# A change to a kernel

A Trainium2 kernel in raw Bass. Each change is traced through the code before it is run; then its result is given, and at the end why.

## The inputs

The reference program's inputs, by name, type and shape:

~~~text
L0_attn_x: float32 [8, 256, 128]
L0_attn_W_in: float32 [256, 128]
L0_attn_W_conv: float32 [128, 1, 4]
L0_attn_b_conv: float32 [128]
L0_attn_W_xproj: float32 [32, 128]
L0_attn_W_dt: float32 [128, 128]
L0_attn_b_dt: float32 [128]
L0_attn_A_log: float32 [128, 16]
L0_attn_ln_gamma: float32 [128]
L0_attn_ln_beta: float32 [128]
L0_attn_W_out: float32 [128, 128]
L0_attn_b_out: float32 [128]
L0_ffn_gate_w: float32 [8, 128]
L0_ffn_gate_up_w: float32 [8, 1024, 128]
L0_ffn_down_w: float32 [8, 128, 512]
~~~

## The kernel

This version passes the check below. Parts that the changes do not touch are left out, as marked.

~~~python
from contextlib import ExitStack
import concourse.bass as bass
from concourse import mybir
ALU = mybir.AluOpType
ACT = mybir.ActivationFunctionType
AX = mybir.AxisListType
F32 = mybir.dt.float32
F32R = mybir.dt.float32r
BF16 = mybir.dt.bfloat16
I32 = mybir.dt.int32
I16 = mybir.dt.int16
U32 = mybir.dt.uint32
P = 128
B, L, D = 8, 256, 128
T = B * L
C = T // P
GROUPS, GC = 4, C // 4
GT = GC * P
E, F, TOPK = 8, 512, 2
# ... lines 20 to 30 stand in the diff
TAPS = 4
PAD = TAPS
# ... lines 33 to 38 left out
Y_AFTER = 3
Y_BANK = (0, 1, 7, 6)
# ... lines 41 to 54 stand in the diff
K_BLOCK = K_TILE + C
K_P = K_BLOCK + J
K_SEL = K_P + 1
K_COLS = K_SEL + 2 * N
V_BCONV, V_BDT, V_GAMMA, V_BETA, V_CONV = 0, 1, 2, 3, 4
V_ALOG = V_CONV + TAPS
V_COLS = V_ALOG + N
M_INX, M_INZ, M_DT, M_OUT, M_BOUT, M_BC = 0, D, 2 * D, 3 * D, 4 * D, 5 * D
# ... lines 63 to 81 stand in the diff
            return ctx.enter_context(nc.sbuf_tensor(name, shape, dt))
        def sem(name):
            return ctx.enter_context(nc.semaphore(name))
        xn_dram = [nc.dram_tensor(f"xn_rows_{l}", (T, D), F32).ap() for l in range(2)]
        y_dram = [nc.dram_tensor(f"expert_rows_{l}", (TOPK * T, D), F32).ap() for l in range(2)]
        ps = ctx.enter_context(nc.psum_tensor("ps", [P, 8, 512], F32))
        consts = sb("consts", [P, K_COLS])
        vectors = sb("vectors", [P, V_COLS])
        mats = sb("mats", [P, M_COLS])
        ident = consts[:, K_IDENT:K_IDENT + P]
        tri_b = sb("tri_b", [P, P], BF16)
# ... lines 93 to 102 stand in the diff
        conv_w = sb("conv_w", [P, TAPS, P])
        out_g = sb("out_g", [P, P])
        out_w = sb("out_w", [P, P])
        out_c = sb("out_c", [P, P])
        beta_b = sb("beta_b", [P, P])
# ... lines 108 to 126 left out
        ldiff = sb("ldiff", [P, C])
        e2 = sb("e2", [P, C])
# ... lines 129 to 134 left out
        slot = sb("slot", [P, C, E])
# ... lines 136 to 151 left out
        le_end = sb("le_end", [P, NT, E])
# ... lines 153 to 173 stand in the diff
        soft = shared[:, 0:4 * GT]
        c_row = shared[:, 4 * GT:8 * GT].rearrange("p (r t) -> p r t", r=4)
        bc = sb("bc", [P, T], BF16)
        bc_rest = hidden[0:2 * 2 * N, 2, :]
# ... lines 178 to 188 stand in the diff
        xnT_padded = sem("xnT_padded")
        var_ready, rstd_ready, shift_ready = sem("var_ready"), sem("rstd_ready"), sem("shift_ready")
        xn_ready, xn_last_ready = sem("xn_ready"), sem("xn_last_ready")
        xn_turned, xnT_ready = sem("xn_turned"), sem("xnT_ready")
        xn_stored = [sem(f"xn_stored_{g}") for g in range(GROUPS)]
        lgT_ready, lgT_copied = sem("lgT_ready"), sem("lgT_copied")
        logits_ready, ldiff_ready, e2_ready = sem("logits_ready"), sem("ldiff_ready"), sem("e2_ready")
        picked_ready, prefix_ready = sem("picked_ready"), sem("prefix_ready")
        onehot_ready, onehot_used = sem("onehot_ready"), sem("onehot_used")
        index_ready = sem("index_ready")
        gathered = [sem(f"gathered_{r}") for r in range(RING)]
        scattered = [sem(f"scattered_{r}") for r in range(RING)]
# ... lines 201 to 208 stand in the diff
        xz_done, silu_done, gate_ready = sem("xz_done"), sem("silu_done"), sem("gate_ready")
        proj_done, abs_done, exp_done, log_done = sem("proj_done"), sem("abs_done"), sem("exp_done"), sem("log_done")
        pos_done = sem("pos_done")
        dg_ready, bc_hi_done, bc_rest_done, bc_mid_done, bc_ready = (
            sem("dg_ready"), sem("bc_hi_done"), sem("bc_rest_done"), sem("bc_mid_done"), sem("bc_ready"))
        cb_added, decay_padded, delta_ready = sem("cb_added"), sem("decay_padded"), sem("delta_ready")
        pool_delta_ready, pool_dg_ready = sem("pool_delta_ready"), sem("pool_dg_ready")
        b_spread, c_spread, c_copied, decay_ready = sem("b_spread"), sem("c_spread"), sem("c_copied"), sem("decay_ready")
        bx_ready, h_ready, hc_ready, hc_summed = sem("bx_ready"), sem("h_ready"), sem("hc_ready"), sem("hc_summed")
        yT_ready, y_turned, out_done, out_added = sem("yT_ready"), sem("y_turned"), sem("out_done"), sem("out_added")
        out_scaled_s = sem("out_scaled")
        yvar_ready, yrstd_ready = sem("yvar_ready"), sem("yrstd_ready")
        stored = sem("stored")
# ... lines 222 to 225 left out
        def y_bank(q):
            if isinstance(q, int):
                return ps[:, 7 - q % 2, :]
# ... lines 229 to 247 stand in the diff
            for g in range(GROUPS):
                sp.dma_start(x[:, grp(g), :], x_in[:, grp(g), :]).then_inc(x_loaded[g], 16)
                if g == 0:
# ... lines 251 to 258 stand in the diff
                for g in range(GROUPS):
# ... lines 260 to 275 stand in the diff
            for g in range(GROUPS):
                sp.wait_ge(x_moved, GROUPS + g + 1)
                sp.dma_start(out[:, grp(g), :], x[:, grp(g), :]).then_inc(stored, 16)
            sp.wait_ge(stored, 16 * GROUPS)
        @block.gpsimd
        def _(pool):
# ... lines 282 to 289 left out
            pool.memset(xnT[:, :, 0:PAD], 0.0).then_inc(xnT_padded, 1)
# ... lines 291 to 299 left out
            def ffn(l):
                t0 = l * NT
                def get(t):
                    r = t % RING
                    if t >= RING:
                        pool.wait_ge(x_turned, t0 + t - RING + 1)
                    pool.indirect_dma_start(
                        out=xg[:, r, :], out_offset=None, in_=xn_dram[l],
                        in_offset=bass.IndirectOffsetOnAxis(ap=get_i[:, t:t + 1].bitcast(U32), axis=0),
                        bounds_check=T - 1, oob_is_err=False).then_inc(gathered[r], 16)
                def put(t):
                    pool.wait_ge(y_ready, t0 + t + 1)
                    pool.indirect_dma_start(
                        out=y_dram[l], in_=ysb[:, t % RING, :], in_offset=None,
                        out_offset=bass.IndirectOffsetOnAxis(ap=put_i[:, t:t + 1].bitcast(U32), axis=0),
                        bounds_check=TOPK * T - 1, oob_is_err=False).then_inc(scattered[t % RING], 16)
                pool.wait_ge(index_ready, l + 1)
                for g in range(GROUPS):
# ... lines 318 to 330 stand in the diff
                                   spread(half_w[:, 1, grp(g)], 2, [P, GC, D]), ALU.mult).then_inc(y_scaled[1], 1)
            def mamba():
# ... lines 333 to 340 left out
                pool.wait_ge(setup_copied, 3)
                pool.wait_ge(xn_ready, 2 * GROUPS)
                pool.tensor_tensor(x[:], x[:], spread(out_c[:], 1, [P, C, D]), ALU.add).then_inc(cb_added, 1)
                pool.wait_ge(cb_added, 1)
                for q in range(DVE_DELTAS, GROUPS):
                    cols = slice(q * GT, (q + 1) * GT)
# ... lines 347 to 351 left out
                    pool.tensor_tensor(gate[:, cols], gate[:, cols], delta[:, cols], ALU.mult).then_inc(pool_dg_ready, 1)
                    pool.wait_ge(pool_dg_ready, q - DVE_DELTAS + 1)
                def step(k, n, ring_new):
                    pool.wait_ge(h_ready, k + 1)
                    pool.wait_ge(c_copied, k + 1)
                    if not ring_new:
                        pool.wait_ge(hc_summed, k - 3)
                    pool.tensor_tensor(hc[:, n % 4, :], hs[:, n % 4, :], c_row[:, n % 4, :],
                                       ALU.mult).then_inc(hc_ready, 1)
                for n in range(N):
                    step(n, n, n < 4)
# ... lines 363 to 372 stand in the diff
                rsqrt_y(g)
# ... lines 374 to 379 left out
        def _(act):
# ... lines 381 to 392 left out
            def copy_logits(g):
# ... lines 394 to 396 left out
                nc.scalar.copy(lgT[:, g % 2, :], ps[0:E, LGT_BANK, :]).then_inc(lgT_copied, 1)
# ... lines 398 to 404 left out
            def scale_experts(l, g):
# ... lines 406 to 408 left out
                                             scale=half_w[:, 0, g * GC + c:g * GC + c + 1])
# ... lines 410 to 461 stand in the diff
                    if q >= 2:
# ... lines 463 to 465 left out
                def split_bc(q):
                    cols = slice(q * GT, (q + 1) * GT)
                    act.wait_ge(proj_done, q + 1)
                    if q < GROUPS - 1:
                        nc.scalar.copy(bc[0:BCR, cols], ps[0:BCR, BC_BANK[q], :]).then_inc(bc_hi_done, 1)
                    nc.scalar.activation(soft[:, cols], ps[:, DT_BANK[q], :], ACT.Abs,
                                         bias=vectors[:, V_BDT:V_BDT + 1]).then_inc(abs_done, 1)
                    if q < GROUPS - 1:
                        act.wait_ge(bc_rest_done, q + 1)
                        nc.scalar.copy(bc[0:2 * 2 * N, cols], bc_rest).then_inc(bc_mid_done, 1)
                def exp_minus(cols, groups):
                    act.wait_ge(abs_done, groups)
                    nc.scalar.activation(soft[:, cols], soft[:, cols], ACT.Exp, scale=-1.0).then_inc(exp_done, 1)
# ... lines 479 to 496 left out
                for q in range(GROUPS):
                    cols = slice(q * GT, (q + 1) * GT)
# ... lines 499 to 503 left out
                def copy_c(k, n, first, ring_new):
# ... lines 505 to 509 left out
                    nc.scalar.copy(c_row[:, n % 4, :], ps[:, 2 + n % 2, :]).then_inc(c_copied, 1)
# ... lines 511 to 523 left out
                for n in range(N):
# ... lines 525 to 546 stand in the diff
                scale_output(g)
            for g in range(ACT_GROUPS):
                normalise(g)
            for g in range(GROUPS):
                copy_turned(2, g)
# ... lines 552 to 557 stand in the diff
        @block.tensor
        def _(pe):
            def keep_clock(n, bank=SPARE_BANK):
                for _ in range(n):
                    pe.matmul(ps[:, bank, :], ones_b[:], spread(ones_b[:], 1, [P, F // P, P]), start=True, stop=True)
            def turn_group(s, g):
                wait_normalised(pe, s, g)
                if g >= 2:
                    pe.wait_ge(xnT_ready, s * GROUPS + g - 1)
# ... lines 567 to 579 stand in the diff
                    at = 2 * g + c // 2, PAD + (c % 2) * P
                    m = pe.matmul(ps[:, LOGITS_BANK[g], (g * GC + c) * E:(g * GC + c + 1) * E],
                                  xnT[:, at[0], at[1]:at[1] + P], mats[:, M_GATE:M_GATE + E],
# ... lines 583 to 590 left out
            def logits_back(g):
                pe.wait_ge(lgT_copied, g + 1)
                for c in range(GC):
# ... lines 594 to 600 stand in the diff
                pe.matmul(ps[:, 3, 0:w], tri_b[:], flat, start=True, stop=False)
# ... lines 602 to 607 stand in the diff
                        j = g * JP + i
# ... lines 609 to 681 stand in the diff
                        pe.wait_ge(gate_ready, q - 1)
                    pe.wait_ge(xnT_ready, GROUPS + q + 1)
                    for k in range(TAPS):
                        start = PAD - TAPS + 1 + k
# ... lines 686 to 689 left out
                def through_w_dt(q):
                    cols = slice(q * GT, (q + 1) * GT)
# ... lines 692 to 769 left out
                for j in range(GROUPS + 2):
                    if j < GROUPS:
                        turn_group(2, j)
                    if 1 <= j < GROUPS + 1:
# ... lines 774 to 780 stand in the diff
                if g < GROUPS:
                    turn_group(0, g)
# ... lines 783 to 798 stand in the diff
            order = [0]
# ... lines 800 to 803 left out
            def statistics(rows, g, ready_sem, var=var_e):
# ... lines 805 to 810 left out
                dve.tensor_scalar(var[:, grp(g)], mv[:, grp(g), 1], EPS, None, ALU.add).then_inc(ready_sem, 1)
# ... lines 812 to 825 left out
            def route(l):
# ... lines 827 to 874 left out
                                      ALU.is_equal).then_inc(onehot_ready, 1)
# ... lines 876 to 882 stand in the diff
                dve.tensor_scalar(half_w[:, 0], den[:], 0.5, None, ALU.mult)
                chain(dve.tensor_tensor(half_w[:, 1], den[:], e2[:], ALU.mult))
                chain(dve.tensor_scalar(half_w[:, 1], half_w[:, 1], 0.5, None, ALU.mult))
                dve.wait_ge(onehot_used, (l + 1) * GROUPS)
                chain(dve.tensor_copy(ids[:], ps[:, 4, 0:NT]))
                chain(dve.scalar_tensor_tensor(out=put_f[:], in0=ids[:], scalar=float(P), in1=ps[:, 4, NT:2 * NT],
                                               op0=ALU.mult, op1=ALU.add))
                chain(dve.tensor_scalar(put_i[:], put_f[:], float((J + 1) * P), None, ALU.add))
# ... lines 891 to 934 stand in the diff
                    i = dve.tensor_tensor(x[:, grp(g), :], x[:, grp(g), :], ybuf[g][:, k], ALU.add)
# ... lines 936 to 939 left out
            def mamba():
                def gate_product(q):
                    dve.wait_ge(silu_done, q + 1)
                    dve.tensor_tensor(gate[:, q * GT:(q + 1) * GT], ps[:, Z_BANK + q % 2, :], silu[:, q % 2, :],
                                      ALU.mult).then_inc(gate_ready, 1)
                def split_bc(q):
                    cols = slice(q * GT, (q + 1) * GT)
# ... lines 947 to 985 left out
                def add_delta(q):
                    cols = slice(q * GT, (q + 1) * GT)
                    dve.wait_ge(log_done, q + 1)
                    dve.tensor_tensor(delta[:, cols], delta[:, cols], soft[:, cols], ALU.add).then_inc(delta_ready, 1)
                def gate_delta(q):
                    cols = slice(q * GT, (q + 1) * GT)
# ... lines 992 to 1060 left out
            dve.wait_ge(consts_in_s, 16)
# ... lines 1062 to 1068 left out
            normalise(0, GROUPS - 1)
# ... lines 1070 to 1089 stand in the diff
            ffn(1)
            for g in range(GROUPS):
                add_experts(1, g)
_INS = ["x_rows", "experts", "consts", "vectors", "mats"]
# ... lines 1094 to 1132 left out
~~~

## The check

Each version is built for the chip and then run in the instruction-level simulator with its race detector on. The run must end, and the outputs must be finite and agree with the reference within bounds. A version can fail by a data race, a semaphore race, a deadlock, NaN or inf, wrong values, a read of memory that it has not written, or a refusal by the build. The simulator fills memory that was never written with NaN and refuses most reads of bytes that still belong to an earlier tile.

## Change 1, to the kernel above

~~~diff
--- before.py
+++ after.py
@@ -20,11 +20,15 @@
 FC = F // P
 J = TOPK * C
 NT = (T * TOPK - E) // P + E
-RING = 3
+RING = 6
 UNROLL = 6
 HEAD = 8
 LOOPS = (NT - 1 - HEAD) // UNROLL
+TURN_AHEAD, TURN_H_AFTER, DOWN_AFTER = 2, 1, 2
+PUT_AFTER = RING + TURN_AHEAD + DOWN_AFTER
+PER_SLOT = tuple(len(range(r, NT, RING)) for r in range(RING))
 HALVES = slice(0, F // 2), slice(F // 2, F)
+GATE_AND_UP = slice(0, F), slice(F, 2 * F)
 GU = 2 * F
 WCOLS = GU + FC * D
 N = 16
@@ -41,14 +45,13 @@
 TURN_BANK = (0, 0, 0)
 LGT_BANK = 7
 LOGITS_BANK = (2, 2, 4, 4)
-ARRIVALS = 4
-DVE_EXPERTS = (0, 2, 7)
-POOL_EXPERTS = tuple(e for e in range(E) if e not in DVE_EXPERTS)
+EARLY_EXPERTS = 5
 ACT_GROUPS = 2
 DVE_DELTAS = 3
-H_BANK = (3, 6, 7)
-RESULT_BANK = (4, 5)
-SPARE_BANK = 5
+X_BANK, GATE_BANK, UP_BANK, HT_BANK, RESULT_BANK = 0, (1, 3), (2, 6), 7, (4, 5)
+SETUP_BANK = 5, 6, 7
+SPLIT_BANK = 5, 6
+SPARE_BANK = 1
 B_LAG, C_LAG = 5, 4
 K_IOTA, K_TRI, K_CENTRE, K_IDENT = 0, P, 2 * P, 3 * P
 K_TILE = 4 * P
@@ -63,19 +66,19 @@
 M_GATE = M_BC + BCR
 M_COLS = M_GATE + E
 assert GU == 2 * FC * D
-assert HEAD + LOOPS * UNROLL == NT - 1 and UNROLL % RING == 0 and UNROLL % 2 == 0
+assert HEAD + LOOPS * UNROLL == NT - 1 and UNROLL % RING == 0 and UNROLL % 6 == 0
 def past(value):
     return not isinstance(value, int) or value > 0
 def tile_steps(engine, step):
-    def peeled(i):
-        step(i, i % RING, i % 2, lambda k: (i + k) // RING)
-    for i in range(1, HEAD):
-        peeled(i)
+    for i in range(HEAD):
+        step(i, i % UNROLL, lambda k: (i + k) // RING)
     with engine.Fori(0, LOOPS) as m:
         for u in range(UNROLL):
-            step(m * UNROLL + (HEAD + u), (HEAD + u) % RING, (HEAD + u) % 2,
+            step(m * UNROLL + (HEAD + u), (HEAD + u) % UNROLL,
                  lambda k: m * (UNROLL // RING) + (HEAD + u + k) // RING)
-    peeled(NT - 1)
+    step(NT - 1, (NT - 1) % UNROLL, lambda k: (NT - 1 + k) // RING)
+def within(t):
+    return not isinstance(t, int) or t < NT
 def macaron_block(nc, x_in, experts_in, consts_in, vectors_in, mats_in, out):
     with ExitStack() as ctx:
         def sb(name, shape, dt=F32):
@@ -93,10 +96,11 @@
         ones_b = sb("ones_b", [P, P], BF16)
         sel_b = sb("sel_b", [P, 2 * N], BF16)
         ones_f = sb("ones_f", [P, E])
-        staging = sb("staging", [P, 2, WCOLS])
         w_hi = sb("w_hi", [P, E, GU], F32R)
         w_lo = sb("w_lo", [P, E, GU], F32R)
-        w_down = sb("w_down", [P, E, FC, 2, D], F32R)
+        w_down = sb("w_down", [P, E, FC * D])
+        minus_ident = sb("minus_ident", [P, P], F32R)
+        ring_space = sb("ring_space", [P, 6 * GT])
         neg_half = sb("neg_half", [P, C])
         table_use = sb("table_use", [P, 4])
         conv_rows = sb("conv_rows", [P, TAPS, P])
@@ -153,21 +157,16 @@
         exp_f = sb("exp_f", [P, NT])
         weights_i = sb("weights_i", [P, NT], I32)
         xg = sb("xg", [P, RING, D])
-        xT_hi = sb("xT_hi", [P, RING, P], F32R)
-        xT_lo = sb("xT_lo", [P, RING, P], F32R)
-        hidden = sb("hidden", [P, WCOLS // F, F])
-        gelu, hact = hidden[:, 0, :], hidden[:, 1, :]
-        hT_hi = sb("hT_hi", [P, RING, F], F32R)
-        hT_lo = sb("hT_lo", [P, RING, F], F32R)
+        xT_hi = sb("xT_hi", [P, 3, P], F32R)
+        xT_lo = sb("xT_lo", [P, 3, P], F32R)
+        hidden = sb("hidden", [P, 4, F])
+        gelu, hact = hidden[:, 0:2], hidden[:, 2:4]
+        hT = sb("hT", [P, 3, F])
         ysb = sb("ysb", [P, RING, D])
         ids = sb("ids", [P, NT])
         gate = sb("gate", [P, T])
-        ring_space = staging[:].rearrange("p a b -> p (a b)")
-        ya = ring_space[:, 0:2 * D].rearrange("p (h d) -> p h d", h=2)
         ybuf = [rows.rearrange("p (k c d) -> p k c d", k=TOPK, c=GC) for rows in
                 [ring_space[:, i * TOPK * GT:(i + 1) * TOPK * GT] for i in range(3)] + [gate[:, 0:TOPK * GT]]]
-        arrival = [staging[:, 0, :], staging[:, 1, :], gate[:, 0:WCOLS],
-                   hidden[:].rearrange("p r f -> p (r f)")]
         delta = xn[:].rearrange("p c d -> p (c d)")
         hc = shared[:, 0:4 * GT].rearrange("p (r t) -> p r t", r=4)
         silu = shared[:, 4 * GT:6 * GT].rearrange("p (r t) -> p r t", r=2)
@@ -178,11 +177,12 @@
         rings = ring_space[:, 0:6 * GT].rearrange("p (r t) -> p r t", r=6)
         lgT = shared[0:E, 4 * GT:6 * GT].rearrange("p (r t) -> p r t", r=2)
         out_scaled = shared[:, 0:4 * GT].rearrange("p (q t) -> p q t", q=GROUPS)
-        bx, hs = [rings[:, 0], rings[:, 1], gelu, hact], rings[:, 2:6]
+        bx, hs = [rings[:, 0], rings[:, 1], gelu[:, 0], gelu[:, 1]], rings[:, 2:6]
         consts_in_s, vectors_in_s, mats_in_s = sem("consts_loaded"), sem("vectors_loaded"), sem("mats_loaded")
         x_loaded = [sem(f"x_loaded_{g}") for g in range(GROUPS)]
-        w_loaded = [sem(f"w_loaded_{i}") for i in range(ARRIVALS)]
-        w_hi_done, w_lo_by_dve, w_lo_by_pool = sem("w_hi_done"), sem("w_lo_by_dve"), sem("w_lo_by_pool")
+        w_loaded, down_loaded = [sem(f"w_loaded_{e}") for e in range(E)], sem("down_loaded")
+        w_hi_done, w_rest_made, w_lo_done = sem("w_hi_done"), sem("w_rest_made"), sem("w_lo_done")
+        minus_ident_ready = sem("minus_ident_ready")
         dve_order, act_order, pool_order = sem("dve_order"), sem("act_order"), sem("pool_order")
         consts_ready = sem("consts_ready")
         setup_mm, setup_copied = sem("setup_mm"), sem("setup_copied")
@@ -201,8 +201,8 @@
         x_turned, xT_hi_done, xT_ready = sem("x_turned"), sem("xT_hi_done"), sem("xT_ready")
         gate_done, gelu_done = sem("gate_done"), sem("gelu_done")
         up_done, hact_done = sem("up_done"), sem("hact_done")
-        h_turned, hT_hi_done, hT_ready = sem("h_turned"), sem("hT_hi_done"), sem("hT_ready")
-        down_done, ya_done, y_ready = sem("down_done"), sem("ya_done"), sem("y_ready")
+        h_turned, hT_ready = sem("h_turned"), sem("hT_ready")
+        down_done, y_ready = sem("down_done"), sem("y_ready")
         y_loaded = [sem(f"y_loaded_{g}") for g in range(GROUPS)]
         y_scaled = [sem("y_scaled_by_act"), sem("y_scaled_by_pool")]
         x_moved = sem("x_moved")
@@ -229,19 +229,11 @@
             return ps[:, bass.ds(q + 5, 1), :].rearrange("p o t -> p (o t)")
         def grp(g):
             return slice(g * GC, (g + 1) * GC)
-        def result(half, cols):
-            return ps[:, RESULT_BANK[half], cols]
         def wait_normalised(engine, s, g):
             if s == 2 and g >= ACT_GROUPS:
                 engine.wait_ge(xn_last_ready, g - ACT_GROUPS + 1)
             else:
                 engine.wait_ge(xn_ready, s * GROUPS + g + 1)
-        def w_rest(engine, e, done):
-            engine.wait_ge(w_hi_done, e + 1)
-            come = arrival[e % ARRIVALS]
-            engine.tensor_tensor(w_lo[:, e, :], come[:, 0:GU], w_hi[:, e, :].bitcast(F32), ALU.subtract)
-            engine.tensor_tensor(w_down[:, e, :, 1, :], come[:, GU:WCOLS].rearrange("p (f d) -> p f d", f=FC),
-                                 w_down[:, e, :, 0, :].bitcast(F32), ALU.subtract).then_inc(done, 1)
         block = ctx.enter_context(nc.Block())
         @block.sync
         def _(sp):
@@ -251,8 +243,8 @@
                     sp.dma_start(consts[:], consts_in).then_inc(consts_in_s, 16)
             sp.dma_start(mats[:], mats_in).then_inc(mats_in_s, 16)
             sp.dma_start(vectors[:], vectors_in).then_inc(vectors_in_s, 16)
-            for e in range(ARRIVALS):
-                sp.dma_start(arrival[e], experts_in[:, e, :]).then_inc(w_loaded[e], 16)
+            for e in range(EARLY_EXPERTS):
+                sp.dma_start(w_lo[:, e, :].bitcast(F32), experts_in[:, e, 0:GU]).then_inc(w_loaded[e], 16)
             for l in range(2):
                 rows = xn_dram[l].rearrange("(c p) d -> p c d", p=P)
                 y_rows = y_dram[l].rearrange("(k c p) d -> p k c d", k=TOPK, p=P)
@@ -260,16 +252,11 @@
                     wait_normalised(sp, 2 * l, g)
                     sp.dma_start(rows[:, grp(g), :], xn[:, grp(g), :]).then_inc(xn_stored[g], 16)
                 if l == 0:
-                    for e in range(ARRIVALS, E):
-                        before = e - ARRIVALS
-                        sp.wait_ge(w_hi_done, before + 1)
-                        if before in DVE_EXPERTS:
-                            sp.wait_ge(w_lo_by_dve, DVE_EXPERTS.index(before) + 1)
-                        else:
-                            sp.wait_ge(w_lo_by_pool, POOL_EXPERTS.index(before) + 1)
-                        sp.dma_start(arrival[e % ARRIVALS], experts_in[:, e, :]).then_inc(w_loaded[e % ARRIVALS], 16)
+                    for e in range(EARLY_EXPERTS, E):
+                        sp.dma_start(w_lo[:, e, :].bitcast(F32), experts_in[:, e, 0:GU]).then_inc(w_loaded[e], 16)
+                    sp.dma_start(w_down[:], experts_in[:, :, GU:WCOLS]).then_inc(down_loaded, 16)
                 for r in range(RING):
-                    sp.wait_ge(scattered[r], 16 * (l + 1) * (NT // RING))
+                    sp.wait_ge(scattered[r], 16 * (l + 1) * PER_SLOT[r])
                 for g in range(GROUPS):
                     for k in range(TOPK):
                         sp.dma_start(ybuf[g][:, k], y_rows[:, k, grp(g), :]).then_inc(y_loaded[g], 16)
@@ -318,13 +305,11 @@
                     pool.wait_ge(xn_stored[g], 16 * (l + 1))
                 for t in range(RING):
                     get(t)
-                for t in range(RING, NT + RING):
+                for t in range(RING, NT + PUT_AFTER):
                     if t < NT:
                         get(t)
-                    if t >= 2 * RING:
-                        put(t - 2 * RING)
-                for t in range(NT - RING, NT):
-                    put(t)
+                    if t >= PUT_AFTER:
+                        put(t - PUT_AFTER)
             def scale_experts(l, g):
                 pool.wait_ge(y_loaded[g], 16 * TOPK * (l + 1))
                 pool.tensor_tensor(ybuf[g][:, 1], ybuf[g][:, 1],
@@ -363,10 +348,10 @@
                 with pool.Fori(1, GROUPS) as q:
                     for n in range(N):
                         step(q * N + n, n, False)
+            pool.wait_ge(consts_in_s, 16)
+            pool.tensor_scalar(minus_ident[:], ident, -1.0, None, ALU.mult).then_inc(minus_ident_ready, 1)
             for g in range(GROUPS):
                 rsqrt(0, g)
-            for e in POOL_EXPERTS:
-                w_rest(pool, e, w_lo_by_pool)
             ffn(0)
             mamba()
             for g in range(GROUPS):
@@ -410,52 +395,39 @@
                 i.then_inc(y_scaled[0], 1)
             def load_table(function, i):
                 nc.scalar.activation(table_use[:, i:i + 1], consts[:, 0:1], function)
-            def split_weights(e):
-                act.wait_ge(w_loaded[e % ARRIVALS], 16 * (e // ARRIVALS + 1))
-                come = arrival[e % ARRIVALS]
-                nc.scalar.copy(w_hi[:, e, :], come[:, 0:GU])
-                nc.scalar.copy(w_down[:, e, :, 0, :], come[:, GU:WCOLS].rearrange("p (f d) -> p f d", f=FC)
-                               ).then_inc(w_hi_done, 1)
+            def second_weight(l):
+                act.wait_ge(ldiff_ready, l + 1)
+                nc.scalar.activation(e2[:], ldiff[:], ACT.Exp).then_inc(e2_ready, 1)
             def ffn(l):
                 t0 = l * NT
-                act.wait_ge(ldiff_ready, l + 1)
-                nc.scalar.activation(e2[:], ldiff[:], ACT.Exp).then_inc(e2_ready, 1)
-                load_table(ACT.Gelu, 2 + l)
-                def x_hi(t, r):
+                def x_hi(t, slot):
                     act.wait_ge(x_turned, t0 + t + 1)
-                    if past(t0 + t - RING + 1):
-                        act.wait_ge(up_done, t0 + t - RING + 1)
-                    nc.scalar.copy(xT_hi[:, r, :], ps[:, 0, 0:P]).then_inc(xT_hi_done, 1)
-                def act_gelu(t):
+                    if past(t0 + t - 2):
+                        act.wait_ge(up_done, t0 + t - 2)
+                    nc.scalar.copy(xT_hi[:, slot % 3, :], ps[:, X_BANK, 0:P]).then_inc(xT_hi_done, 1)
+                def act_gelu(t, slot):
                     act.wait_ge(gate_done, t0 + t + 1)
-                    if past(t0 + t):
-                        act.wait_ge(hact_done, 2 * (t0 + t))
+                    if past(t0 + t - 1):
+                        act.wait_ge(hact_done, 2 * (t0 + t - 1))
                     for half in HALVES:
-                        nc.scalar.activation(gelu[:, half], ps[:, 1, half], ACT.Gelu).then_inc(gelu_done, 1)
-                def h_hi(t, r):
+                        nc.scalar.activation(gelu[:, slot % 2, half], ps[:, GATE_BANK[slot % 2], half], ACT.Gelu
+                                             ).then_inc(gelu_done, 1)
+                def hT_copy(t, slot):
                     act.wait_ge(h_turned, t0 + t + 1)
-                    if past(t0 + t - RING + 1):
-                        act.wait_ge(down_done, t0 + t - RING + 1)
-                    nc.scalar.copy(hT_hi[:, r, :], ps[:, H_BANK[r], :]).then_inc(hT_hi_done, 1)
-                def y_first(t, half):
-                    act.wait_ge(down_done, t0 + t + 1)
-                    if past(t0 + t - 1):
-                        act.wait_ge(y_ready, t0 + t - 1)
-                    nc.scalar.copy(ya[:, half], result(half, slice(0, D))).then_inc(ya_done, 1)
-                def step(i, r, half, rounds):
-                    if not (isinstance(i, int) and i == NT - 1):
-                        x_hi(i + 1, (r + 1) % RING)
-                    act_gelu(i)
-                    h_hi(i - 1, (r - 1) % RING)
-                    if not (isinstance(i, int) and i == 1):
-                        y_first(i - 2, half)
-                x_hi(0, 0)
-                act_gelu(0)
-                x_hi(1, 1)
+                    if past(t0 + t - 2):
+                        act.wait_ge(down_done, t0 + t - 2)
+                    nc.scalar.copy(hT[:, slot % 3, :], ps[:, HT_BANK, :]).then_inc(hT_ready, 1)
+                def step(i, slot, rounds):
+                    act_gelu(i, slot)
+                    if past(i - TURN_H_AFTER + 1):
+                        hT_copy(i - TURN_H_AFTER, slot - TURN_H_AFTER)
+                    if within(i + TURN_AHEAD):
+                        x_hi(i + TURN_AHEAD, slot + TURN_AHEAD)
+                for t in range(TURN_AHEAD):
+                    x_hi(t, t)
                 tile_steps(act, step)
-                h_hi(NT - 1, (NT - 1) % RING)
-                y_first(NT - 2, (NT - 2) % 2)
-                y_first(NT - 1, (NT - 1) % 2)
+                for t in range(NT - TURN_H_AFTER, NT):
+                    hT_copy(t, t % UNROLL)
             def mamba():
                 def input_silu(q):
                     act.wait_ge(xz_done, q + 1)
@@ -525,22 +497,34 @@
                     copy_c((GROUPS - 1) * N + n, n, False, False)
                     if n + 1 < N:
                         decay(GROUPS - 1, n + 1)
+            def hi_part(e):
+                act.wait_ge(w_loaded[e], 16)
+                nc.scalar.copy(w_hi[:, e, :], w_lo[:, e, :].bitcast(F32)).then_inc(w_hi_done, 1)
+            def lo_part(e):
+                for i, half in enumerate(GATE_AND_UP):
+                    act.wait_ge(w_rest_made, 2 * e + i + 1)
+                    nc.scalar.copy(w_lo[:, e, half], ps[:, SPLIT_BANK[i], :]).then_inc(w_lo_done, 1)
             for g in range(GROUPS):
                 copy_turned(0, g)
-                if g:
-                    split_weights(g - 1)
-            for e in range(GROUPS - 1, E):
-                split_weights(e)
-            act.wait_ge(setup_mm, 1)
-            nc.scalar.copy(conv_w[:].rearrange("p a b -> p (a b)"), ps[:, 5, :]).then_inc(setup_copied, 1)
-            act.wait_ge(setup_mm, 2)
-            nc.scalar.copy(out_w[:], ps[:, 6, 0:P]).then_inc(setup_copied, 1)
+            for e in range(E):
+                hi_part(e)
+                if e:
+                    lo_part(e - 1)
+                if e == E - 2:
+                    second_weight(0)
+            lo_part(E - 1)
+            act.wait_ge(vectors_in_s, 16)
             nc.scalar.activation(neg_a[:], vectors[:, V_ALOG:V_ALOG + N], ACT.Exp).then_inc(act_order, 1)
             order[0] += 1
             act.wait_ge(act_order, order[0])
             nc.scalar.mul(neg_a[:], neg_a[:], -1.0).then_inc(act_order, 1)
             order[0] += 1
             act.wait_ge(act_order, order[0])
+            load_table(ACT.Gelu, 2)
+            act.wait_ge(setup_mm, 1)
+            nc.scalar.copy(conv_w[:].rearrange("p a b -> p (a b)"), ps[:, SETUP_BANK[0], :]).then_inc(setup_copied, 1)
+            act.wait_ge(setup_mm, 2)
+            nc.scalar.copy(out_w[:], ps[:, SETUP_BANK[1], 0:P]).then_inc(setup_copied, 1)
             ffn(0)
             mamba()
             for g in range(GROUPS):
@@ -552,6 +536,8 @@
                 if g:
                     copy_logits(g - 1)
             copy_logits(GROUPS - 1)
+            second_weight(1)
+            load_table(ACT.Gelu, 3)
             ffn(1)
             for g in range(GROUPS):
                 scale_experts(1, g)
@@ -567,13 +553,17 @@
                 for c in range(GC):
                     t = pe.transpose(ps[:, TURN_BANK[s] + g % 2, c * P:(c + 1) * P], xn[:, g * GC + c, :], ident)
                 t.then_inc(xn_turned, 1)
-            gu_hi, gu_lo = (w[:].rearrange("p e w -> p (e w)") for w in (w_hi, w_lo))
-            dn_hi_lo = w_down[:].rearrange("p e f s d -> p (e f s d)")
-            def split_product(acc, x_hi, x_lo, first, expert):
-                cols = bass.ds(expert, F)
-                pe.matmul(acc, x_hi, gu_hi[:, first:][:, cols], start=True, stop=False)
-                pe.matmul(acc, x_hi, gu_lo[:, first:][:, cols], start=False, stop=False)
-                return pe.matmul(acc, x_lo, gu_hi[:, first:][:, cols], start=False, stop=True)
+            flat_hi, flat_lo, flat_down = (w[:].rearrange("p e w -> p (e w)") for w in (w_hi, w_lo, w_down))
+            def split_weights(e):
+                pe.wait_ge(w_hi_done, e + 1)
+                if e == 0:
+                    pe.wait_ge(minus_ident_ready, 1)
+                for i, half in enumerate(GATE_AND_UP):
+                    if e:
+                        pe.wait_ge(w_lo_done, 2 * (e - 1) + i + 1)
+                    pe.matmul(ps[:, SPLIT_BANK[i], :], ident, w_lo[:, e, half].bitcast(F32), start=True, stop=False)
+                    pe.matmul(ps[:, SPLIT_BANK[i], :], minus_ident[:], w_hi[:, e, half],
+                              start=False, stop=True).then_inc(w_rest_made, 1)
             def logits(g):
                 pe.wait_ge(xnT_ready, g + 1)
                 for c in range(GC):
@@ -594,7 +584,7 @@
                     m = pe.transpose(ps[:, LOGITS_BANK[g], (g * GC + c) * E:(g * GC + c + 1) * E],
                                      lgT[:, g % 2, c * P:(c + 1) * P], ident[0:E, 0:E])
                 m.then_inc(logits_ready, 1)
-            def route(l):
+            def prefix(l):
                 pe.wait_ge(picked_ready, l + 1)
                 flat = picked[:].rearrange("p c e -> p (c e)")
                 w = (C + 1) * E
@@ -602,6 +592,7 @@
                 for s in range(1, C + 1):
                     m = pe.matmul(ps[:, 3, s * E:w], ones_b[:], flat[:, 0:w - s * E], start=False, stop=(s == C))
                 m.then_inc(prefix_ready, 1)
+            def onehot(l):
                 for g in range(GROUPS):
                     pe.wait_ge(onehot_ready, l * GROUPS + g + 1)
                     for i in range(JP):
@@ -609,73 +600,84 @@
                         m = pe.matmul(ps[:, 4, 0:2 * NT], in_row[:, g % 2, :, i],
                                       ids_rhs[:, :, g, :, i], start=(j == 0), stop=(j == J - 1))
                     m.then_inc(onehot_used, 1)
+            def setup():
+                pe.wait_ge(consts_ready, 1)
+                for k in range(TAPS):
+                    m = pe.transpose(ps[:, SETUP_BANK[0], k * P:(k + 1) * P], conv_rows[:, k, :], ident)
+                m.then_inc(setup_mm, 1)
+                pe.matmul(ps[:, SETUP_BANK[1], 0:P], consts[:, K_CENTRE:K_CENTRE + P], out_g[:],
+                          start=True, stop=True).then_inc(setup_mm, 1)
+                pe.matmul(ps[:, SETUP_BANK[2], 0:P], beta_b[:], mats[:, M_OUT:M_OUT + D],
+                          start=True, stop=True).then_inc(setup_mm, 1)
             def ffn(l):
                 t0 = l * NT
-                def turn_x(t, r, n):
-                    pe.wait_ge(gathered[r], (l * (NT // RING) + n + 1) * 16)
+                def turn_x(t, slot, n):
+                    r = slot % RING
+                    pe.wait_ge(gathered[r], (l * PER_SLOT[r] + n + 1) * 16)
                     if past(t0 + t):
                         pe.wait_ge(xT_ready, t0 + t)
-                    pe.transpose(ps[:, 0, 0:P], xg[:, r, :], ident).then_inc(x_turned, 1)
-                def gate_p(t, r, expert):
+                    pe.transpose(ps[:, X_BANK, 0:P], xg[:, r, :], ident).then_inc(x_turned, 1)
+                def split_product(acc, slot, expert, first):
+                    hi, lo = (w[:, bass.ds(expert + first, F)] for w in (flat_hi, flat_lo))
+                    pe.matmul(acc, xT_hi[:, slot % 3, :], hi, start=True, stop=False)
+                    pe.matmul(acc, xT_hi[:, slot % 3, :], lo, start=False, stop=False)
+                    return pe.matmul(acc, xT_lo[:, slot % 3, :], hi, start=False, stop=True)
+                def gate_up(t, slot):
+                    expert = weights_at(slot, GU)
                     pe.wait_ge(xT_ready, t0 + t + 1)
+                    if past(t0 + t - 1):
+                        pe.wait_ge(gelu_done, 2 * (t0 + t - 1))
+                    split_product(ps[:, GATE_BANK[slot % 2], :], slot, expert, 0).then_inc(gate_done, 1)
+                    if past(t0 + t - 1):
+                        pe.wait_ge(hact_done, 2 * (t0 + t - 1))
+                    split_product(ps[:, UP_BANK[slot % 2], :], slot, expert, F).then_inc(up_done, 1)
+                def turn_h(t, slot):
                     if past(t0 + t):
-                        pe.wait_ge(gelu_done, 2 * (t0 + t))
-                    split_product(ps[:, 1, :], xT_hi[:, r, :], xT_lo[:, r, :], 0, expert).then_inc(gate_done, 1)
-                def up_p(t, r, expert):
-                    if past(t0 + t):
-                        pe.wait_ge(hact_done, 2 * (t0 + t))
-                    split_product(ps[:, 2, :], xT_hi[:, r, :], xT_lo[:, r, :], F, expert).then_inc(up_done, 1)
-                def turn_h(t, r):
-                    if past(t0 + t - RING + 1):
-                        pe.wait_ge(hT_ready, t0 + t - RING + 1)
+                        pe.wait_ge(hT_ready, t0 + t)
                     for f in range(FC):
                         if f % 2 == 0:
                             pe.wait_ge(hact_done, 2 * (t0 + t) + f // 2 + 1)
-                        m = pe.transpose(ps[:, H_BANK[r], f * P:(f + 1) * P], hact[:, f * P:(f + 1) * P], ident)
+                        m = pe.transpose(ps[:, HT_BANK, f * P:(f + 1) * P], hact[:, slot % 2, f * P:(f + 1) * P], ident)
                     m.then_inc(h_turned, 1)
-                def down_p(t, r, half):
-                    expert = weights_at(r)
+                def down(t, slot):
+                    expert = weights_at(slot, FC * D)
                     pe.wait_ge(hT_ready, t0 + t + 1)
                     if past(t0 + t - 1):
                         pe.wait_ge(y_ready, t0 + t - 1)
                     for f in range(FC):
-                        w = dn_hi_lo[:, 2 * f * D:]
-                        pe.matmul(result(half, slice(0, 2 * D)), hT_hi[:, r, f * P:(f + 1) * P], w[:, bass.ds(expert, 2 * D)],
-                                  start=(f == 0), stop=False, skip_group_check=True)
-                        m = pe.matmul(result(half, slice(0, D)), hT_lo[:, r, f * P:(f + 1) * P], w[:, bass.ds(expert, D)],
-                                      start=False, stop=(f == FC - 1), skip_group_check=True)
+                        m = pe.matmul(ps[:, RESULT_BANK[slot % 2], 0:D], hT[:, slot % 3, f * P:(f + 1) * P],
+                                      flat_down[:, bass.ds(expert + f * D, D)], start=(f == 0), stop=(f == FC - 1))
                     m.then_inc(down_done, 1)
-                def read_expert(t, r):
-                    pe.reg_load(weights_reg[r], weights_i[0:1, bass.ds(t, 1)])
-                def weights_at(r):
-                    return pe.snap(weights_reg[r], min_val=0, max_val=(E - 1) * GU)
+                def read_expert(t, slot):
+                    pe.reg_load(weights_reg[slot % UNROLL], weights_i[0:1, bass.ds(t, 1)])
+                def weights_at(slot, width):
+                    return pe.snap(weights_reg[slot % UNROLL], min_val=0, max_val=E - 1) * width
                 pe.wait_ge(index_ready, l + 1)
                 keep_clock(6)
-                pe.wait_ge(w_lo_by_dve, len(DVE_EXPERTS))
-                pe.wait_ge(w_lo_by_pool, len(POOL_EXPERTS))
+                if l == 0:
+                    setup()
                 read_expert(0, 0)
-                read_expert(1, 1)
-                turn_x(0, 0, 0)
-                first = weights_at(0)
-                gate_p(0, 0, first)
-                up_p(0, 0, first)
-                turn_x(1, 1, 0)
-                def step(i, r, half, rounds):
-                    after = (r + 1) % RING
-                    expert = weights_at(r)
-                    if not (isinstance(i, int) and i == NT - 1):
-                        turn_x(i + 1, after, rounds(1))
-                    gate_p(i, r, expert)
-                    turn_h(i - 1, (r - 1) % RING)
-                    up_p(i, r, expert)
-                    if not (isinstance(i, int) and i == 1):
-                        down_p(i - 2, (r - 2) % RING, half)
-                    if not (isinstance(i, int) and i == NT - 1):
-                        read_expert(i + 1, after)
+                for t in range(TURN_AHEAD):
+                    turn_x(t, t, 0)
+                pe.wait_ge(w_lo_done, 2 * E)
+                pe.wait_ge(down_loaded, 16)
+                def step(i, slot, rounds):
+                    if l == 0 and isinstance(i, int) and i == 1:
+                        pe.wait_ge(setup_copied, 3)
+                    if within(i + 1):
+                        read_expert(i + 1, slot + 1)
+                    gate_up(i, slot)
+                    if past(i - TURN_H_AFTER + 1):
+                        turn_h(i - TURN_H_AFTER, slot - TURN_H_AFTER)
+                    if within(i + TURN_AHEAD):
+                        turn_x(i + TURN_AHEAD, slot + TURN_AHEAD, rounds(TURN_AHEAD))
+                    if past(i - DOWN_AFTER + 1):
+                        down(i - DOWN_AFTER, slot - DOWN_AFTER)
                 tile_steps(pe, step)
-                turn_h(NT - 1, (NT - 1) % RING)
-                down_p(NT - 2, (NT - 2) % RING, (NT - 2) % 2)
-                down_p(NT - 1, (NT - 1) % RING, (NT - 1) % 2)
+                for t in range(NT - TURN_H_AFTER, NT):
+                    turn_h(t, t % UNROLL)
+                for t in range(NT - DOWN_AFTER, NT):
+                    down(t, t % UNROLL)
             def mamba():
                 def through_w_in(q):
                     if q >= 2:
@@ -774,7 +776,7 @@
                         logits_turned(j - 1)
                     if j >= 2:
                         logits_back(j - 2)
-            weights_reg = [pe.alloc_register(f"weights_{r}") for r in range(RING)]
+            weights_reg = [pe.alloc_register(f"weights_{r}") for r in range(UNROLL)]
             pe.wait_ge(consts_in_s, 16)
             pe.wait_ge(xnT_padded, 1)
             for g in range(GROUPS + 1):
@@ -783,16 +785,18 @@
                 if g:
                     pe.wait_ge(mats_in_s, 16)
                     logits(g - 1)
-            pe.wait_ge(consts_ready, 1)
-            for k in range(TAPS):
-                m = pe.transpose(ps[:, 5, k * P:(k + 1) * P], conv_rows[:, k, :], ident)
-            m.then_inc(setup_mm, 1)
-            pe.matmul(ps[:, 6, 0:P], consts[:, K_CENTRE:K_CENTRE + P], out_g[:], start=True, stop=True).then_inc(setup_mm, 1)
-            pe.matmul(ps[:, 7, 0:P], beta_b[:], mats[:, M_OUT:M_OUT + D], start=True, stop=True).then_inc(setup_mm, 1)
-            route(0)
+            for e in range(3):
+                split_weights(e)
+            prefix(0)
+            for e in range(3, 5):
+                split_weights(e)
+            onehot(0)
+            for e in range(5, E):
+                split_weights(e)
             ffn(0)
             mamba()
-            route(1)
+            prefix(1)
+            onehot(1)
             ffn(1)
         @block.vector
         def _(dve):
@@ -876,7 +880,7 @@
                 chain(dve.tensor_tensor(le_end[:], spread(consts[:, K_IOTA:K_IOTA + NT], 2, [P, NT, E]),
                                         spread(tile_end[:], 1, [P, NT, E]), ALU.is_ge))
                 chain(dve.tensor_reduce(exp_f[:], le_end[:], AX.X, ALU.add))
-                dve.tensor_scalar(weights_i[:], exp_f[:], float(E - 1), float(GU), ALU.min, ALU.mult)
+                dve.tensor_scalar(weights_i[:], exp_f[:], float(E - 1), None, ALU.min)
                 dve.wait_ge(e2_ready, l + 1)
                 chain(dve.tensor_scalar(den[:], e2[:], 1.0, None, ALU.add))
                 chain(dve.reciprocal(den[:], den[:]))
@@ -891,44 +895,37 @@
                 dve.tensor_scalar(get_i[:], put_i[:], T - 1, None, ALU.bitwise_and).then_inc(index_ready, 1)
             def ffn(l):
                 t0 = l * NT
-                def x_lo(t, r):
+                def x_lo(t, slot):
                     dve.wait_ge(xT_hi_done, t0 + t + 1)
-                    if past(t0 + t - RING + 1):
-                        dve.wait_ge(up_done, t0 + t - RING + 1)
-                    dve.tensor_tensor(xT_lo[:, r, :], ps[:, 0, 0:P], xT_hi[:, r, :].bitcast(F32),
+                    if past(t0 + t - 2):
+                        dve.wait_ge(up_done, t0 + t - 2)
+                    dve.tensor_tensor(xT_lo[:, slot % 3, :], ps[:, X_BANK, 0:P], xT_hi[:, slot % 3, :].bitcast(F32),
                                       ALU.subtract).then_inc(xT_ready, 1)
-                def h_act(t):
+                def h_act(t, slot):
                     dve.wait_ge(up_done, t0 + t + 1)
-                    if past(t0 + t):
-                        dve.wait_ge(h_turned, t0 + t)
+                    if past(t0 + t - 1):
+                        dve.wait_ge(h_turned, t0 + t - 1)
                     for i, half in enumerate(HALVES):
                         dve.wait_ge(gelu_done, 2 * (t0 + t) + i + 1)
-                        dve.tensor_tensor(hact[:, half], ps[:, 2, half], gelu[:, half], ALU.mult).then_inc(hact_done, 1)
-                def h_lo(t, r):
-                    dve.wait_ge(hT_hi_done, t0 + t + 1)
-                    if past(t0 + t - RING + 1):
-                        dve.wait_ge(down_done, t0 + t - RING + 1)
-                    dve.tensor_tensor(hT_lo[:, r, :], ps[:, H_BANK[r], :], hT_hi[:, r, :].bitcast(F32),
-                                      ALU.subtract).then_inc(hT_ready, 1)
-                def y_sum(t, r, half, n):
-                    dve.wait_ge(ya_done, t0 + t + 1)
-                    if past(l * (NT // RING) + n):
-                        dve.wait_ge(scattered[r], (l * (NT // RING) + n) * 16)
-                    dve.tensor_tensor(ysb[:, r, :], result(half, slice(D, 2 * D)), ya[:, half], ALU.add).then_inc(y_ready, 1)
-                def step(i, r, half, rounds):
-                    if not (isinstance(i, int) and i == NT - 1):
-                        x_lo(i + 1, (r + 1) % RING)
-                    h_act(i)
-                    h_lo(i - 1, (r - 1) % RING)
-                    if not (isinstance(i, int) and i == 1):
-                        y_sum(i - 2, (r - 2) % RING, half, rounds(-2))
-                x_lo(0, 0)
-                h_act(0)
-                x_lo(1, 1)
+                        dve.tensor_tensor(hact[:, slot % 2, half], ps[:, UP_BANK[slot % 2], half], gelu[:, slot % 2, half],
+                                          ALU.mult).then_inc(hact_done, 1)
+                def y_copy(t, slot, n):
+                    r = slot % RING
+                    dve.wait_ge(down_done, t0 + t + 1)
+                    if past(l * PER_SLOT[r] + n):
+                        dve.wait_ge(scattered[r], (l * PER_SLOT[r] + n) * 16)
+                    dve.tensor_copy(ysb[:, r, :], ps[:, RESULT_BANK[slot % 2], 0:D]).then_inc(y_ready, 1)
+                def step(i, slot, rounds):
+                    h_act(i, slot)
+                    if within(i + TURN_AHEAD):
+                        x_lo(i + TURN_AHEAD, slot + TURN_AHEAD)
+                    if past(i - DOWN_AFTER + 1):
+                        y_copy(i - DOWN_AFTER, slot - DOWN_AFTER, rounds(-DOWN_AFTER))
+                for t in range(TURN_AHEAD):
+                    x_lo(t, t)
                 tile_steps(dve, step)
-                h_lo(NT - 1, (NT - 1) % RING)
-                y_sum(NT - 2, (NT - 2) % RING, (NT - 2) % 2, (NT - 2) // RING)
-                y_sum(NT - 1, (NT - 1) % RING, (NT - 1) % 2, (NT - 1) // RING)
+                for t in range(NT - DOWN_AFTER, NT):
+                    y_copy(t, t % UNROLL, t // RING)
             def add_experts(l, g):
                 for k in range(TOPK):
                     dve.wait_ge(y_scaled[k], l * GROUPS + g + 1)
@@ -1070,20 +1067,18 @@
             dve.tensor_copy(iota_x[:], spread(consts[:, K_IOTA:K_IOTA + P], 2, [P, P, JP]))
             dve.tensor_scalar(tile_x[:], spread(consts[:, K_IOTA:K_IOTA + NT], 2, [P, NT, JP]), float(P), None, ALU.mult)
             dve.tensor_copy(block_b[:], consts[:, K_BLOCK:K_BLOCK + J])
+            dve.wait_ge(xnT_padded, 1)
+            route(0)
             dve.wait_ge(mats_in_s, 16)
             dve.wait_ge(vectors_in_s, 16)
-            dve.wait_ge(xnT_padded, 1)
             for k in range(TAPS):
                 dve.tensor_scalar(conv_rows[:, k, :], mats[:, M_INX:M_INX + D], vectors[:, V_CONV + k:V_CONV + k + 1],
                                   None, ALU.mult)
             dve.tensor_scalar(out_g[:], mats[:, M_OUT:M_OUT + D], vectors[:, V_GAMMA:V_GAMMA + 1], None, ALU.mult)
             dve.tensor_copy(beta_b[:], vectors[:, V_BETA:V_BETA + 1].to_broadcast([P, P])).then_inc(consts_ready, 1)
-            for e in DVE_EXPERTS[:-1]:
-                w_rest(dve, e, w_lo_by_dve)
-            route(0)
-            w_rest(dve, DVE_EXPERTS[-1], w_lo_by_dve)
             dve.wait_ge(setup_mm, 3)
-            dve.tensor_tensor(out_c[:], ps[:, 7, 0:P], mats[:, M_BOUT:M_BOUT + D], ALU.add).then_inc(setup_copied, 1)
+            dve.tensor_tensor(out_c[:], ps[:, SETUP_BANK[2], 0:P], mats[:, M_BOUT:M_BOUT + D], ALU.add
+                              ).then_inc(setup_copied, 1)
             ffn(0)
             mamba()
             route(1)
~~~

### Trace

1. The diff, in order.
- Constants: `RING` 3→6, `TURN_AHEAD, TURN_H_AFTER, DOWN_AFTER = 2, 1, 2`, `PUT_AFTER`, `PER_SLOT`, new bank names (`SETUP_BANK` 5,6,7, `SPLIT_BANK` 5,6, `SPARE_BANK` 5→1), and `tile_steps` now starting at 0.
- SBUF: `staging` goes; `ring_space` and `minus_ident` come; `w_down` is halved; `hidden` has 4 rows; `hT` replaces hi/lo; `xg` and `ysb` have 6 slots.
- Semaphores: `w_loaded[e]`, `down_loaded`, `w_rest_made`, `w_lo_done`, `minus_ident_ready`.
- SP: early experts go directly into `w_lo`, the rest later, then `w_down`.
- Pool: `put` trails by `PUT_AFTER`; `minus_ident` is made.
- ACT: `hi_part`, `lo_part`, `second_weight`, a new ffn pipeline.
- PE: `split_weights`, `prefix`/`onehot`, `setup()` moved into `ffn(0)`, new pipeline.
- DVE: `weights_i` unscaled, new ffn, `route(0)` before `consts_ready`.

2. Sizes. T=2048, C=16, J=32, NT=31+8=39, HEAD=8, LOOPS=5, and 8+30=38=NT-1, so the assert holds. `PER_SLOT`=(7,7,7,6,6,6), sum 39. Space: staging -12288, w_down -16384, hT -6144, ring_space +12288, minus_ident +512, xg and ysb +3072, hidden +2048. That is -16896 bytes per partition, so space closes.

3. Slots. `slot` is i mod 6, and 6 is divisible by 2 and 3. At i=0 the helpers for i-1 and i-2 are skipped by `past`. At i=8 (m=0, u=0) the slot is 2; `turn_x(10, 4, rounds(2))` has n=(8+2)//6=1, and 10//6=1. At i=38 the slot is 2, and `within(40)` stops the look-ahead. Gathers use slot 2's count (6+1)*16 for tile 38. Closed.

4. Can the Pool queue deadlock? `put(t)` is issued at loop value t+10, after `get(t+10)`, which needs `x_turned` t+5, so tile t+4 turned. `y_copy(t+6)` needs scatter t. PE's turn of tile t+4 is in step t+2, before `down(t)`, and far before `y_copy(t+6)` binds. The last puts come at 39..48 without gets. Closed. Layer 1 waits use `l * PER_SLOT[r] + n`, matching SP's `16 * (l + 1) * PER_SLOT[r]`.

5. FFN banks and rings. Gate bank reuse at tile t waits `gelu_done, 2*(t0+t-1)`, so tile t-2 is drained. The up bank uses `hact_done` likewise. HT bank 7 waits `hT_ready, t0+t`; `hT` slot%3 waits `down_done, t0+t-2`. Result banks wait `y_ready, t0+t-1`. `hact` slot%2 waits `h_turned, t0+t-1`. `xT_hi` slot%3 waits `up_done, t0+t-2`. Each distance equals the number of buffers. In layer 1, t0=39 is odd, so tile 0 reuses tile 38's bank; PE passes through `index_ready, 2` on DVE, which has finished `y_copy(38)`. That closes it.

6. Expert offsets. `weights_i` is 0..7; times GU plus 512 plus 512 ends at 8192, the width of `flat_hi`. Times 512 plus 384 plus 128 ends at 4096, the width of `flat_down`. In range. Registers: tile i-2 is read at step i while i+1 is loaded, four live of six.

7. Aliases. `bc_rest = hidden[0:64, 2, :]` is now `hact[:, 0]`. Its last reader in ffn(0) is the transpose of tile 38 on PE. The DVE write of `bc_rest` stands in left-out lines, but ACT's printed consumer runs after `proj_done`, and the remaining lines cannot be judged. `bx` takes `gelu` rows; layer 1 gelu starts only after `gate_done`, behind DVE's `index_ready`. No printed line fails here.

8. Weight split. ACT: `hi_part(e)` waits `w_loaded[e], 16` and copies `w_lo` as F32 into `w_hi`. PE waits `w_hi_done, e+1`, then the ident product minus `w_hi` in bank 5 (gate half) and bank 6 (up half), incrementing `w_rest_made`. ACT's `lo_part(e)` waits `2*e+i+1` and writes `w_lo`. PE's read of that half is complete by then. The identity products plus subtraction give w - w_hi. `minus_ident` is written by Pool before `minus_ident_ready`. For e≥1 PE waits `w_lo_done, 2*(e-1)+i+1` before reusing each bank: e=7 waits 13 and 14. The loop itself closes.

9. Startup deadlock? PE does split 0-2, `prefix(0)`, split 3-4, `onehot(0)`, split 5-7. ACT at e=5 does `hi_part(5)`, `lo_part(4)`; at e=6 `hi_part(6)`, `lo_part(5)`, then `second_weight(0)`. DVE produces one-hots before it waits `e2_ready`. `lo_part(5)` needs PE's split 5, after onehots that DVE has already produced. No cycle is visible.

10. What frees banks 5 and 6 after expert 7? PE's last split ends with `w_rest_made` = 16. Next on PE: `pe.wait_ge(index_ready, l + 1)`, `keep_clock(6)` on bank 1, then `setup()`, which waits `consts_ready, 1` and writes by `pe.transpose(ps[:, SETUP_BANK[0], ...])` into bank 5 and a `start=True` matmul into bank 6. The reader is ACT's `lo_part(7)`: it waits `w_rest_made` 15 and 16, then copies all 512 columns of banks 5 and 6.

11. Does `index_ready` order that? DVE increments it after `onehot_used, 4` and `e2_ready, 1`. `onehot_used` 4 comes before PE's split 5. `e2_ready` comes from `second_weight(0)` at e=6, before ACT's `hi_part(7)`, `lo_part(6)` and `lo_part(7)`. So neither covers `lo_part(7)`.

12. Does `consts_ready` order it? DVE raises it after `route(0)`, `mats_in_s`, `vectors_in_s` and its own constant work; no ACT event after e=6 is included. `w_lo_done` is a new name, so an untouched left-out line cannot wait on it. PE's own `w_lo_done` waits reach 14 only; expert 7's copies bring 15 and 16. `pe.wait_ge(w_lo_done, 2 * E)` stands after `setup()` and the first two `turn_x`. ACT's next increments, `act_order` and `setup_copied`, are not waited on before `setup()`.

13. The six clock matmuls only take time. The Trainium skill (PSUM) says different engines on one bank × quadrant must be kept apart by semaphores and that a PE write against a ScalarE read is a collision. Here the write of banks 5 and 6 and ACT's read have no order. If the write came early, `w_lo` of expert 7 would also be wrong.

14. Remaining places. `keep_clock` on bank 1 in ffn(0): ACT's `copy_turned` of bank 1 precedes `logits(3)`, which waits `xnT_ready, 4`. `HT_BANK` 7 and `UP_BANK` 6 are first used from step 1, behind `setup_copied, 3`. Closed. Calls of `keep_clock` in left-out lines cannot be judged.

15. Weighing: the pipeline counts, slots and offsets close. One fault stands: PE's `setup()` overwrites banks 5 and 6 with nothing ordering it after ACT's `lo_part(7)`. The missing order exists on every schedule, though the damage depends on timing. The forecast is a PSUM data race on bank 5 first, met before any tile is computed.

Verdict before the run: it fails with a data race (chance of passing: 13 in 100).

### Result

The version failed with a data race.

~~~text
PsumBankConflict: PSUM bank conflict (core 0): PE WRITE(ps) and the earlier Activation READ(ps) both use PSUM bank 5, partitions 0-31, and nothing orders them: the earlier instruction is Activation instruction #28 and engine PE is only synchronized with Activation instructions through #27.
Prior Instruction I-1039 : ACT TensorCopy wait:S[w_rest_made]>=15 out=[dt.float32r@w_lo_set+7168:[[8192, 128], [1, 512]]] in=[dt.float32@ps_set+2560:[[4096, 128], [1, 512]]]  update:S[w_lo_done]++1
Current Instruction I-2054 :  PE Matmult wait:S[consts_ready]>=1 out=[dt.float32@ps_set+2560:[[4096, 128], [1, 128]]] in=[dt.float32@consts_set+384:[[593, 128], [1, 128]], dt.float32@conv_rows_set:[[512, 128], [1, 128]]] start_tensor_calc=True stop_tensor_calc=True is_transpose=True tile_size=(128, 128) tile_position=(0, 0) 
~~~

## Trying a fix

Steps 10 to 12 already found this fault. `I-1039`, Activation instruction #28, is `lo_part(7)` reading bank 5 after `w_rest_made` 15; `I-2054` is the first transpose of `setup()`, and PE knows Activation only through #27. The `w_lo_done` wait for both halves must precede `setup()`.

~~~diff
--- before.py
+++ after.py
@@ -655,4 +655,5 @@
                 pe.wait_ge(index_ready, l + 1)
                 keep_clock(6)
+                pe.wait_ge(w_lo_done, 2 * E)
                 if l == 0:
                     setup()
@@ -660,5 +661,4 @@
                 for t in range(TURN_AHEAD):
                     turn_x(t, t, 0)
-                pe.wait_ge(w_lo_done, 2 * E)
                 pe.wait_ge(down_loaded, 16)
                 def step(i, slot, rounds):
~~~

Count 16 of `w_lo_done` includes both reads of `lo_part(7)`, so banks 5 and 6 are free before `setup()`. ACT reaches those copies without needing `setup_mm`, and PE has already issued all sixteen `w_rest_made` increments, so the earlier wait closes no cycle. The matrix products stay behind the same wait. What remains is a fault hidden behind this first one, most likely in the mamba part, where left-out calls of `keep_clock` may now meet bank 1. Chance of passing: 77 in 100.

The patched version deadlocked.

~~~text
DeadlockException: Deadlock detected!
simulate(): machine quiescent with 5 timeline(s) still parked — deadlock:
  Core 0: PL waits for DVE, DVE waits for ACT, ACT waits for PE, PE waits for PL.
  The program has branches, so an instruction said to be still to come may never run.
  Core 0: PL is stuck at I-436 (RegisterMove, just before kernel.py:299): y_ready (Sem170) is 35 and must be >= 36. DVE I-5286 (TensorCopy, kernel.py:917) adds 1 on each pass of its loop, and DVE is stuck in that loop at I-5384; 23 more instructions would add to it.
  Core 0: DVE is stuck at I-5384 (EventSemaphore, just before kernel.py:902): xT_hi_done (Sem161) is 39 and must be >= 40. ACT I-1155 (TensorCopy, kernel.py:407) adds 1 on each pass of its loop, and ACT is stuck in that loop at I-1228; 21 more instructions would add to it.
[cut]
~~~

### A second try, on top of the first

The run shows the bank fault gone and a second one that it hid, missed by step 3. `Fori` covers `i` 8 to 37, since 8 + 5*6 = 38. In it `within` passes anything that is no `int`, so at `i` = 37 PE, ACT and DVE look ahead to tile 39, while the last tile is 38. The patched `turn_x` then waits `gathered[3]` for 7*16, but slot 3 gets 6 gathers. ACT made 39 `xT_hi_done`; DVE wants 40 in `x_lo`, before `y_copy(35)`, so `y_ready` stays 35 and Pool's `put(35)` wants 36. The rest of the message is cut. The change's `TURN_AHEAD` of 2 set it off against `LOOPS`, sized for one. A repair must end the loop by tile 36 and peel the remainder, keeping `HEAD`, slots and rounds unchanged.

~~~diff
--- before.py
+++ after.py
@@ -24,6 +24,6 @@
 UNROLL = 6
 HEAD = 8
-LOOPS = (NT - 1 - HEAD) // UNROLL
 TURN_AHEAD, TURN_H_AFTER, DOWN_AFTER = 2, 1, 2
+LOOPS = (NT - TURN_AHEAD - HEAD) // UNROLL
 PUT_AFTER = RING + TURN_AHEAD + DOWN_AFTER
 PER_SLOT = tuple(len(range(r, NT, RING)) for r in range(RING))
@@ -67,5 +67,5 @@
 M_COLS = M_GATE + E
 assert GU == 2 * FC * D
-assert HEAD + LOOPS * UNROLL == NT - 1 and UNROLL % RING == 0 and UNROLL % 6 == 0
+assert HEAD + LOOPS * UNROLL <= NT - TURN_AHEAD and UNROLL % RING == 0 and UNROLL % 6 == 0
 def past(value):
     return not isinstance(value, int) or value > 0
@@ -77,5 +77,6 @@
             step(m * UNROLL + (HEAD + u), (HEAD + u) % UNROLL,
                  lambda k: m * (UNROLL // RING) + (HEAD + u + k) // RING)
-    step(NT - 1, (NT - 1) % UNROLL, lambda k: (NT - 1 + k) // RING)
+    for i in range(HEAD + LOOPS * UNROLL, NT):
+        step(i, i % UNROLL, lambda k: (i + k) // RING)
 def within(t):
     return not isinstance(t, int) or t < NT
~~~

`LOOPS` becomes 29 // 6 = 4, so the loop covers tiles 8 to 31 and looks ahead to 33 at most. Tiles 32 to 38 are peeled with integer `i`, where `within` cuts tiles 39 and 40. Slot 32 % 6 = 2 continues the loop's slots, and the counts agree on all three engines. More code is unrolled. The main risk is a third fault in mamba or the second FFN layer, which no run has reached. Chance of passing: 77 in 100.

The patched version passed the check.

The run confirms both patches together, in the simulator and not on a chip; the deadlock run alone had shown the bank fault gone. They cure the faults and add some order: `setup()` and the first turns now wait for expert 7's copies. The dynamic loop has four trips in place of five. Two demands are too strong. "must precede `setup()`": free banks would serve. "keeping `HEAD`": `HEAD` = 7 with five trips also ends at tile 36.

## Why change 1 failed

The deciding rule is on the Trainium skill's PSUM page: two engines that share a bank and quadrant need semaphore order. A wait that comes after the write does not order that write. A chip could collide or give expert 7 wrong low parts, depending on timing.

Before the change the weights were split in SBUF, out of `arrival`, so the setup products in banks 5 to 7 met no reader of a weight split.

The second fault follows another rule: a wait for a count that its semaphore can no longer reach never passes. The old loop reached the same last dynamic tile, but looked ahead by one, to tile 38, which exists. The old `step` tested for an integer `NT - 1`, which sufficed because that tile was peeled. `within` has the same blind spot for loop expressions, and a look-ahead of two needs at least two peeled tiles.

The trace in hindsight. Steps 10 to 12 decided the first fault, and the message confirms the bank 5 pair.

Step 3 is false: "At i=38 the slot is 2, and `within(40)` stops the look-ahead" skips the dynamic i=37 (m=4, u=5), where `within` returns True for a non-int. The deadlock run bears this out: 16*7 = 112 is asked of `gathered[3]`, and `PER_SLOT[3]` = 6 gives 96 in layer 0. Step 4's answer "Closed" to whether the Pool queue can deadlock fails with it: it did not follow the look-ahead to tile 39, and Pool is stuck at `put(35)`.

Step 15 is therefore false in "the pipeline counts, slots and offsets close" and "One fault stands". In the patched version the last dynamic i is 31, which turns tile 33.

The first try's forecast also looked in the wrong place for a hidden fault: it named mamba, and the fault lay in the tile loop of `ffn(0)`.

Steps 7 and 14 left points to omitted lines.

To carry over. When one engine writes a PSUM bank that another has read, check that the writer waits for the last read before its first write to that bank, not after it. When a look-ahead guard is always true for a loop expression, evaluate the last dynamic trip against the tile count.
